# A change to a kernel

A Trainium2 kernel in Tile. Each change is traced through the code before it is run; then its result is given, and at the end why.

## The inputs

From the reference program:

~~~python
kernel_name = 'mk_adj_resnorm_d4_adj_512_a36b6e'
~~~

The reference program's inputs, by name, type and shape:

~~~text
x: float32 [2708, 512]
adj: float32 [2708, 2708]
L1_gnn_W_sa: float32 [512, 512]
L1_gnn_a_sa: float32 [1, 1024]
L1_gnn_W_gcnb: float32 [512, 512]
L1_gnn_b_gcnb: float32 [512]
L1_gnn_Wa: float32 [1, 1024]
L1_gnn_ba: float32 [1]
L1_gnn_Wb: float32 [1, 1024]
L1_gnn_bb: float32 [1]
L2_gnn_weight: float32 [4, 512, 512]
L3_gnn_W: float32 [512, 512]
L3_gnn_b: float32 [512]
~~~

## The kernel

This version passes the check below. Parts that the changes do not touch are left out, as marked.

~~~python
from contextlib import ExitStack
import concourse.bass as bass
import concourse.tile as tile
from concourse import mybir
from concourse._compat import with_exitstack
from concourse.masks import make_identity
F32 = mybir.dt.float32
BF = mybir.dt.bfloat16
AF = mybir.ActivationFunctionType
ALU = mybir.AluOpType
P = 128
EPS = 1e-5
NH = 1354
KT = 11
RANGES = [(0, 384), (384, 384), (768, 256), (1024, 330)]
RANGES0 = [(768, 256), (0, 384), (384, 384), (1024, 330)]
PLAIN = dict(P1=0, P7=1, P5=2, P6=3, P4=4, P3=5, P2=6)
FIRST = [("11", "B11", "a"), ("12", "B21", "a"), ("11", "B12", "b"), ("12", "B22", "b"),
# ... lines 19 to 29 stand in the diff
    nc = tc.nc
    N, D = x.shape
    NT = 2 * KT
    DC = D // P
    HD = D // 2
    assert N == 2 * NH and D == 512
    const = ctx.enter_context(tc.tile_pool(name="const", bufs=1))
    feat = ctx.enter_context(tc.tile_pool(name="feat", bufs=1))
    pool = ctx.enter_context(tc.tile_pool(name="pool", bufs=1))
    small = ctx.enter_context(tc.tile_pool(name="small", bufs=6))
    psum = ctx.enter_context(tc.tile_pool(name="psum", bufs=1, space=bass.MemoryType.PSUM))
    dram = ctx.enter_context(tc.tile_pool(name="dram", bufs=1, space=bass.MemoryType.DRAM))
    ident = const.tile([P, P], F32, name="ident")
# ... lines 43 to 54 left out
    gate = const.tile([P, NT, 2], F32, name="gate")
    rcol = const.tile([P, NT, 2], F32, name="rcol")
    rdeg = const.tile([P, NT], F32, name="rdeg")
    wab_sb = const.tile([P, 2 * DC, 2], F32, name="wab_sb")
# ... lines 59 to 73 stand in the diff
        return pool.tile([P, 384], F32, name=nm, tag="ring", bufs=RING)
    def tmp(nm):
        return pool.tile([P, 384], F32, name=nm, tag="tmp", bufs=NTMP)
    def trans(nm):
        return pool.tile([P, 384], F32, name=nm, tag="ring", bufs=RING)
    def nat(nm):
        return pool.tile([P, D], F32, name=nm, tag="nat", bufs=6)
    def mask_tile():
        return pool.tile([P, 384], BF, name="mask", tag="mask", bufs=6)
    def bank(nm, shape=None):
        return psum.tile(shape or [P, D], F32, name=nm, tag="x", bufs=8)
    events = []
# ... lines 86 to 136 stand in the diff
        q = x_source(src, k)[("B11", "B12", "B21", "B22").index(s)]
        t = b12_tile(k) if s == "B12" else new_x(s, k)
        eng.dma_start(out=t[:w], in_=q)
    def next_x(base, src, sums=0.95, halves=-0.25):
        q = nc.gpsimd
        for k in range(KT):
            f = k / KT
            if (k * P) < RANGES[-1][0]:
# ... lines 145 to 148 left out
                at(base - 0.85 + f, lambda k=k: x_load(src, k, "B21", q))
                at(base + 0.1 + f, lambda k=k: x_last(k))
            else:
                at(base + halves + 0.05 * (k - 8), lambda k=k: x_load(src, k, "B22", q))
# ... lines 153 to 173 stand in the diff
            pb = base + 7 * r - plain
            ph = PLAIN
            ks = range(nk)
            def load(ij, k, R0=R0, n=n, r=r, plain=plain):
                hi, hj = int(ij[0]) - 1, int(ij[1]) - 1
                w = wt(k)
# ... lines 180 to 196 stand in the diff
            def comb(dst, a, b, op, k, n=n, r=r, R0=R0):
                w = wt(k)
# ... lines 199 to 204 stand in the diff
            cw = {"s3": 0.3, "s1": 1.25, "s2": 2.1, "s4": 4.3}
            pw = {ij: (p + 0.3, f) for ij, (p, f) in when.items()}
            if plain:
                when = {"11": (-4.0, 0.2), "12": (-3.8, 0.2), "21": (-2.4, 0.4), "22": (-1.6, 0.4)}
                pw = {"11": (-0.9, 0.6), "12": (-0.3, 0.6), "21": (3.3, 0.9), "22": (4.1, 0.9)}
# ... lines 210 to 217 stand in the diff
                f = 0.75 * k / nk
                at(pb + cw["s3"] + f, lambda k=k, comb=comb: comb("s3", "11", "21", ALU.subtract, k))
                at(pb + cw["s1"] + f, lambda k=k, comb=comb: comb("21", "21", "22", ALU.add, k))
                at(pb + cw["s2"] + f, lambda k=k, comb=comb: comb("11", "21", "11", ALU.subtract, k))
                at(pb + cw["s4"] + f, lambda k=k, comb=comb: comb("11", "12", "11", ALU.subtract, k))
            B = {}
            def step(p, k, k0, k1, B=B, n=n, r=r):
                home, start = {"P1": ("u", 1), "P6": ("u", 0), "P7": ("c", 1), "P4": ("c", 0), "P5": ("d", 1),
                               "P3": ("d", 0), "P2": ("a", 1)}[p]
                w = wt(k)
                for c in range(2):
                    if k == k0 and start:
                        B[home, c] = bank("acc" + home)
                    nc.tensor.matmul(B[home, c][:, :n], X[STAT[p], k][:w, c * P : (c + 1) * P],
                                     A[r, MOV[p], k][:w, :n], start=bool(start and k == k0), stop=k == k1,
                                     skip_group_check=True)
            def plain_step(i, k, B=B, n=n, r=r):
                ij, st, home = FIRST[i]
# ... lines 236 to 241 left out
            if plain:
                for i in range(8):
                    for k in ks:
                        at(pb + i + k / nk, lambda i=i, k=k, step=plain_step: step(i, k))
            for p, i in ph.items() if not plain else ():
# ... lines 247 to 253 stand in the diff
                    at(pb + pos[k], lambda p=p, k=k, step=step, o=order: step(p, k, o[0], o[-1]))
            T = {}
            C = {}
# ... lines 257 to 260 left out
            def add(nm, t, other, h, e, T=T, B=B, C=C, n=n):
                for c in range(2):
                    o = B[other, c] if len(other) == 1 else T[other, c]
                    d = T[t, c] if nm == t else tmp(nm)
                    nc.vector.tensor_tensor(d[:, :n], T[t, c][:, :n], o[:, :n], ALU.add)
                    T[nm, c] = d
                    if h is not None:
                        C[h, 2 * e + c] = d
# ... lines 269 to 293 left out
    def layernorm(dsts, y, w, on_scalar=False):
        st = small.tile([P, 6], F32, name="st")
# ... lines 296 to 303 left out
        for d, c0, c1 in dsts:
# ... lines 305 to 308 left out
    def targets(t, direct, nm):
        if direct:
            k = t % KT
            return [(new_x("B11", k), 0, HD), (b12_tile(k), HD, D)]
        o = nat(nm)
        return [(o, 0, D)]
    def store(dst, dsts, w):
        for d, c0, c1 in dsts:
            nc.gpsimd.dma_start(out=dst[:, c0:c1], in_=d[:w])
    def cols(dsts, c):
        for d, c0, c1 in dsts:
            if c0 <= c * P < c1:
                return d[:, c * P - c0 : (c + 1) * P - c0]
    def untranspose(C, h, lo, w):
        ps = bank("ps_n")
        for c in range(DC):
            nc.tensor.transpose(ps[:w, c * P : (c + 1) * P], C[h, c][:, lo : lo + w], ident)
        return ps
    def transposed(dsts, w):
        ps = bank("ps_t", [P, DC, P])
        for c in range(DC):
            nc.tensor.transpose(ps[:, c, :w], cols(dsts, c)[:w], ident[:w, :w])
        t = pool.tile([P, DC, P], F32, name="xT", tag="xT", bufs=2)
        nc.scalar.copy(t[:, :, :w], ps[:, :, :w])
        return t
# ... lines 334 to 347 stand in the diff
    V = {}
    def tiles_of(R0, n):
# ... lines 350 to 356 stand in the diff
    def count_mask(R0, n, h, i, t=None, on_vector=False):
        w = wt(i % KT)
        t = cnt.pop((R0, h, i)) if t is None else t
# ... lines 360 to 374 left out
    def count_row(R0, n, h):
        ts = tiles_of(R0, n)
        r = small.tile([P, 2, 4], F32, name="r", bufs=2)
        ps = cnt.pop(h)
# ... lines 379 to 385 left out
    def spread_row(R0, n, h):
        r = cnt.pop((R0, h))
        pr = bank("pr")
        for j, q in enumerate(tiles_of(R0, n)):
# ... lines 390 to 400 stand in the diff
    def prep0(r, R0, n, h, hj, k, a):
        w = wt(k)
        t = trans("s")
        nc.vector.scalar_tensor_tensor(t[:w, :n], a[:w, :n], 0.0, row[R0, h][:w, :n], ALU.is_gt, ALU.mult)
        nc.vector.tensor_tensor(a[:w, :n], a[:w, :n], t[:w, :n], ALU.add)
    def run_sums(R0, n, h, after, quarters=True):
        ps = bank("rs", [P, 4])
# ... lines 408 to 411 left out
        ts = list(range(R0 // P, (R0 + n + P - 1) // P))
# ... lines 413 to 444 left out
    def done0(p0, dp, last, R0, n, h, C, tiles):
        for i, (t, lo, w) in enumerate(tiles):
            got = {}
            def a(t=t, got=got):
                got["x"] = fetch(X0[t])
            def b(t=t, lo=lo, w=w, got=got):
                ps = untranspose(C, h, lo, w)
                y = got["x"]
                nc.vector.scalar_tensor_tensor(y[:w], ps[:w], rd[t][:w], y[:w], ALU.mult, ALU.add)
                o = targets(t, last and not h, "o")
                layernorm(o, y, w, not last)
                store(X1[t], o, w)
            p = p0 + dp * i
# ... lines 458 to 464 stand in the diff
        for n in range(2):
            v = nat("va")
            nc.scalar.dma_start(out=v, in_=bcast(a_sa[:, n * D : (n + 1) * D], D))
            for c in range(DC):
                nc.vector.scalar_tensor_tensor(y, ws[c], 1.0, v, ALU.mult, ALU.mult,
# ... lines 470 to 484 stand in the diff
    for k in range(KT):
        f = k / KT
        at(-5.0 + f, lambda k=k: x0_load(k, "B11"))
        at(-4.5 + 0.3 * f, lambda k=k: x0_load(k, "B21"))
        at(-4.0 + 0.3 * f, lambda k=k: x0_load(k, "B12"))
        at(-3.0 + 0.3 * f, lambda k=k: x0_load(k, "B22"))
# ... lines 491 to 517 stand in the diff
            nc.vector.tensor_scalar(gate_x[:, q, j], sc[:, q, 2 + j], bab_sb[:, j : j + 1], None, ALU.add)
        s01 = small.tile([P, 4], F32, name="s01", bufs=2)
        nc.vector.tensor_scalar(s01[:, :m], sc[:, q, 0], 0.01, None, ALU.mult)
# ... lines 521 to 527 left out
    got1 = {}
    i = 0
    for R0, n in RANGES:
        for h in (1, 0):
# ... lines 532 to 541 stand in the diff
            h = int(ij[0]) - 1
# ... lines 543 to 549 stand in the diff
                nc.vector.scalar_tensor_tensor(d[:w, :n], a[:w, :n], 0.0, d[:w, :n], ALU.not_equal, ALU.add)
        for ij, p in (("11", -0.6), ("21", 0.05), ("22", 1.05), ("12", 3.6)):
            for k in range(KT):
                at(pb + p + 0.8 * k / KT, lambda ij=ij, k=k: tally(ij, k))
        def end(h):
            d = deg.pop((R0, h))
            ps = bank("ds", [P, 4])
            for i, q in enumerate(ts):
                wq = wt(q)
                nc.tensor.matmul(ps[:wq, i : i + 1], d[:, q * P - R0 : q * P - R0 + wq], ones_f, start=True, stop=True)
            for i, q in enumerate(ts):
                wq = wt(q)
# ... lines 562 to 568 stand in the diff
        for i, (t, lo, w) in enumerate(tiles):
            def b(t=t, lo=lo, w=w):
                pz = bank("pz", [P, 2])
                for c in range(DC):
                    nc.tensor.matmul(pz[:w], C[h, c][:, lo : lo + w], wab_sb[:, c, :], start=c == 0,
                                     stop=c == DC - 1)
                nc.vector.tensor_tensor(gate[:w, t, :], pz[:w], gate_x[:w, t, :], ALU.add)
                nc.scalar.activation(gate[:w, t, :], gate[:w, t, :], AF.Sigmoid)
                px = dense(lambda c: C[h, c][:, lo : lo + w], W[1], w)
                y = nat("y")
                nc.vector.tensor_tensor(y[:w], px[:w], vec[1][:w], ALU.add)
# ... lines 580 to 594 stand in the diff
        t = hj * KT + k
        e, f = trans("e"), trans("f")
        nc.scalar.activation(e[:w, :n], row[R0, h][0][:w, :n], AF.Exp, bias=neg_s[:w, t : t + 1])
        nc.scalar.activation(f[:w, :n], row[R0, h][1][:w, :n], AF.Exp, bias=neg_s01[:w, t : t + 1])
        nc.vector.tensor_tensor(e[:w, :n], e[:w, :n], f[:w, :n], ALU.min)
# ... lines 600 to 606 stand in the diff
            nc.vector.tensor_tensor(o, s, eps_col[:w, t : t + 1], ALU.add)
            nc.vector.reciprocal(o, o)
            nc.vector.tensor_tensor(o, o, gate[:w, t, 0:1], ALU.mult)
# ... lines 610 to 613 left out
    def done2(p0, dp, last, R0, n, h, C, tiles):
        gots = []
        for i, (t, lo, w) in enumerate(tiles):
            got = {}
            gots.append(got)
            def a(t=t, got=got):
                got["xb"] = fetch(XB[t])
            def b(t=t, lo=lo, w=w, got=got):
                px = dense(lambda c: C[h, c][:, lo : lo + w], W[2], w)
                y = got["xb"]
                nc.vector.scalar_tensor_tensor(y[:w], px[:w], rd[t][:w], y[:w], ALU.mult, ALU.add)
            def c(t=t, w=w, got=got):
                nc.scalar.activation(got["xb"][:w], got["xb"][:w], AF.Sigmoid)
            def d(t=t, w=w, got=got):
                got["x1"] = fetch(X1[t])
                y = got["x1"]
                nc.vector.tensor_tensor(y[:w], y[:w], got["xb"][:w], ALU.add)
                layernorm([(y, 0, D)], y, w)
# ... lines 632 to 645 stand in the diff
            q = p0 + g * m + 0.02 + 0.04 * i
            at(p - 0.3, a)
            at(p, b)
            at(q, c)
            at(q + 0.1, d)
# ... lines 651 to 729 stand in the diff
        if p < START:
            strict = len(nc.cur_bb.bb.instructions)
    last = {}
    for n, i in enumerate(list(nc.cur_bb.bb.instructions)[:3 * strict]):
        if i.engine in last:
            tc.add_manual_dep(i, last[i.engine].name,
# ... lines 736 to 739 left out
def kernel(x, adj, L1_gnn_W_sa, L1_gnn_a_sa, L1_gnn_W_gcnb, L1_gnn_b_gcnb, L1_gnn_Wa, L1_gnn_ba, L1_gnn_Wb,
# ... lines 741 to 761 left out
    for name, a in host.items():
        a = np.ascontiguousarray(a)
        arrays[f"in_{name}"] = a
        args.append(nc.dram_tensor(f"in_{name}", a.shape, mybir.dt.from_np(a.dtype), kind="ExternalInput").ap())
    args.append(nc.dram_tensor("out_0", host["x"].shape, F32, kind="ExternalOutput").ap())
# ... lines 767 to 770 left out
~~~

## The check

Each version is built for the chip and then run in the instruction-level simulator with its race detector on. The run must end, and the outputs must be finite and agree with the reference within bounds. A version can fail by a data race, a semaphore race, a deadlock, NaN or inf, wrong values, a read of memory that it has not written, or a refusal by the build. The simulator fills memory that was never written with NaN and refuses most reads of bytes that still belong to an earlier tile. Tile gives a tile its slot at its first write; tiles of one tag take their slots in the order in which the code first writes them, while other ready work may be reordered; a deadlock over slots is found when the kernel is built.

## Change 1, to the kernel above

~~~diff
--- before.py
+++ after.py
@@ -19,11 +19,18 @@
          ("21", "B11", "c"), ("22", "B21", "c"), ("21", "B12", "d"), ("22", "B22", "d")]
 STAT = dict(P1="B11", P7="T3", P5="T1", P6="T2", P2="B21", P4="T4", P3="B22")
 MOV = dict(P1="11", P7="s3", P5="21", P6="11", P2="12", P4="22", P3="11")
-RING = 42
+RING = 38
+NTMP = 17
+RANGES2 = [(0, 338), (676, 339)]
+ORDER2 = [["Q3", "Q2", "Q1", "Q6", "Q5", "Q7", "Q4"], ["Q1", "Q6", "Q7", "Q5", "Q4", "Q3", "Q2"]]
+OPS2 = dict(Q1=("11", "B11"), Q2=("12", "B21"), Q3=("s4", "B22"), Q4=("22", "T4"), Q5=("s1", "T1"),
+            Q6=("s2", "T2"), Q7=("s3", "T3"))
+K2 = 5
+SETS = ["B11", "B21", "B22", "T1", "T2", "T3", "T4"]
 START = 5.0
-NTMP = 9
 def wt(k):
     return min(P, NH - k * P) if k < KT else P
+HOME = [("A", 0), ("A", 1), ("A", 2), ("B", 0), ("B", 1), ("C", 0), ("C", 1), ("C", 2), ("D", 0), ("D", 1), ("R", 0)]
 @with_exitstack
 def gnn_kernel(ctx: ExitStack, tc: tile.TileContext, x, adjT, w_sa, a_sa, w_gcn, b_gcn, wab, bab, w_hop, w_out,
                b_out, out):
@@ -59,15 +66,24 @@
     bab_sb = const.tile([P, 2], F32, name="bab_sb")
     vmat = const.tile([P, DC, 4], F32, name="vmat")
     sc = const.tile([P, NT, 4], F32, name="sc")
-    nc.vector.memset(sc, 0.0)
+    sc2 = const.tile([P, NT, 2, 4], F32, name="sc2")
+    nc.vector.memset(sc2, 0.0)
     def feature(nm):
         return [dram.tile([wt(t % KT), D], F32, name=f"{nm}{t}", tag=f"{nm}{t}") for t in range(NT)]
     X1, XB, X2, Y0, Y1, Y2, X3 = (feature(nm) for nm in ("X1_", "XB_", "X2_", "Y0_", "Y1_", "Y2_", "X3_"))
     X0 = [x[h * NH + k * P : h * NH + k * P + wt(k), :] for h in range(2) for k in range(KT)]
     OUT = [out[h * NH + k * P : h * NH + k * P + wt(k), :] for h in range(2) for k in range(KT)]
-    X2T, X3T, SROW, DROW = ({(R0, h): dram.tile([c, w], F32, name=f"{nm}{R0}_{h}", tag=f"{nm}{R0}_{h}")
-                             for R0, w in RANGES for h in range(2)}
-                            for nm, c in (("X2T", D), ("X3T", D), ("SR", 2), ("DR", 1)))
+    SROW = {(R0, h): dram.tile([2, w], F32, name=f"SR{R0}_{h}", tag=f"SR{R0}_{h}")
+            for R0, w in RANGES for h in range(2)}
+    DROW = [dram.tile([1, NH], F32, name=f"DR{h}", tag=f"DR{h}") for h in range(2)]
+    X2T = {(g, h): dram.tile([D, 2 * n], F32, name=f"X2T{g}_{h}", tag=f"X2T{g}_{h}")
+           for g, (_, n) in enumerate(RANGES2) for h in range(2)}
+    X3T = {(g, h, s): dram.tile([D, n], F32, name=f"X3T{g}_{h}{s}", tag=f"X3T{g}_{h}{s}")
+           for g, (_, n) in enumerate(RANGES2) for h in range(2) for s in range(2)}
+    SUMS = ("s1", "s2", "s3", "s4")
+    SD = {m: dram.tile([NH, NH], F32, name=f"A{m}", tag=f"A{m}") for m in SUMS}
+    SE = {(m, g, s): dram.tile([HD, n], F32, name=f"E{m}{g}{s}", tag=f"E{m}{g}{s}")
+          for m in SUMS for g, (_, n) in enumerate(RANGES2) for s in range(2)}
     def bcast(src, n):
         return bass.AP(tensor=src.tensor, offset=src.offset, ap=[[0, P], [1, n]])
     def ring_tile(nm):
@@ -86,51 +102,46 @@
     def at(pos, fn):
         events.append((pos, len(events), fn))
     X = {}
-    def feat_tile(s, k):
-        if k < KT:
-            return feat.tile([P, HD], F32, name=f"{s}_{k}", tag=f"{s}_{k}")
-        return feat.tile([P, HD], F32, name=f"{s}_{k}", tag=f"e{k}_0")
-    EXT = {"T3": (1, 0), "T1": (1, 1), "T2": (2, 0), "B21": (2, 1), "T4": (3, 0), "B22": (3, 1)}
-    ext = {}
-    def ext_tile(s, k):
-        if s == "B11":
-            return feat.tile([P, HD], F32, name=f"eB{k}", tag=f"eB{k}")
-        i, half = EXT[s]
-        if (k, i) not in ext:
-            ext[k, i] = feat.tile([P, D], F32, name=f"e{k}_{i}", tag=f"e{k}_{i}")
-        return ext[k, i][:, half * HD : (half + 1) * HD]
-    def load_w(src, k):
+    groups = {}
+    def group(s, g):
+        shape = [P, HD] if g == "R" else [P, 3, HD]
+        groups[s, g] = (feat.tile(shape, F32, name=f"{s}{g}", tag=f"{s}{g}"), set())
+    def new_x(s, k):
+        X[s, k] = place(s, *HOME[k])
+        return X[s, k]
+    def place(s, g, i):
+        if (s, g) not in groups or i in groups[s, g][1]:
+            group(s, g)
+        t, used = groups[s, g]
+        used.add(i)
+        return t if g == "R" else t[:, i, :]
+    def spare_part(s, g):
+        return groups[s, g][0][:, 2, :]
+    def load_w(src):
         ts = []
         for c in range(DC):
-            t = feat.tile([P, D], F32, name=f"w{k}_{c}", tag=f"e{k}_{c}")
+            t = feat.tile([P, D], F32, name=f"w_{c}", tag=f"w_{c}")
             nc.scalar.dma_start(out=t, in_=src[c * P : (c + 1) * P, :])
             ts.append(t)
         return ts
-    def new_x(s, k):
-        X[s, k] = feat_tile(s, k) if k < KT else ext_tile(s, k)
-        return X[s, k]
     b12 = {}
     def x_sums(k):
         w = wt(k)
         b = b12.pop(k)
         b11, b22 = X["B11", k], X["B22", k]
-        for d, i, j in (("T1", b, b11), ("T2", b22, "T1"), ("T3", b22, b)):
-            j = X[j, k] if isinstance(j, str) else j
-            o = b if d == "T3" and ("B12", k) in X else new_x(d, k)
-            nc.vector.tensor_tensor(o[:w], i[:w], j[:w], ALU.subtract)
+        nc.vector.tensor_tensor(new_x("T1", k)[:w], b[:w], b11[:w], ALU.subtract)
+        nc.vector.tensor_tensor(new_x("T2", k)[:w], b22[:w], X["T1", k][:w], ALU.subtract)
+        X["T3", k] = b
+        nc.vector.tensor_tensor(b[:w], b22[:w], b[:w], ALU.subtract)
         X.pop(("B12", k), None)
     def x_last(k):
         w = wt(k)
         nc.vector.tensor_tensor(new_x("T4", k)[:w], X["B21", k][:w], X["T2", k][:w], ALU.subtract)
     def b12_tile(k):
-        b12[k] = pool.tile([P, HD], F32, name="b12", tag="b12", bufs=4)
+        b12[k] = place("T3", *HOME[k])
         return b12[k]
     def x_source(src, k):
-        if k < KT:
-            lo, hi = src[k], src[KT + k]
-        else:
-            e = (k - KT) * P
-            lo, hi = src[0][e : e + P, :], src[0][HD + e : HD + e + P, :]
+        lo, hi = src[k], src[KT + k]
         return lo[:, :HD], lo[:, HD:], hi[:, :HD], hi[:, HD:]
     def x_load(src, k, s, eng):
         w = wt(k)
@@ -153,21 +164,40 @@
                 at(base + max(halves, 0.1) + 0.05 * (k - 8), lambda k=k: x_load(src, k, "B21", q))
                 at(base + sums + 0.03 * (k - 8), lambda k=k: x_sums(k))
                 at(base + sums + 0.4 + 0.03 * (k - 8), lambda k=k: x_last(k))
-    def next_ext(base, src):
-        for k in (KT, KT + 1):
-            def go(k=k):
-                ext.clear() if k == KT else None
-                for s in ("B11",):
-                    x_load([src], k, s, nc.scalar)
-            at(base + 0.2, go)
-            def rest(k=k):
-                for s in ("B22", "B12", "B21"):
-                    x_load([src], k, s, nc.scalar)
-                x_sums(k)
-                x_last(k)
-            at(base + 1.05 + 0.2 * (k - KT), rest)
-    def sweep(base, nk, ranges, prep=None, extra=None, done=None, evac=None, ext_src=None, lead=0.0, first=False,
-              late=None, sums=False):
+    def next_x2(base, src, ext_src=None):
+        q = nc.gpsimd
+        last = {k: k >= (RANGES2[1][0] // P) for k in range(KT)}
+        def go(s, ks, late):
+            for k in ks:
+                x_load(src, k, s, q)
+            if late and ext_src is not None:
+                c0 = HD if s in ("B12", "B22") else 0
+                for i, g in enumerate("BD"):
+                    r0 = (HD if s in ("B21", "B22") else 0) + i * P
+                    t = place("T3" if s == "B12" else s, g, 2)
+                    nc.scalar.dma_start(out=t, in_=ext_src[r0 : r0 + P, c0 : c0 + HD])
+        for s, p in (("B22", -1.95), ("B21", 0.02), ("B11", 1.6), ("B12", 1.8)):
+            ks = list(range(KT))
+            if s in ("B11", "B12"):
+                early = [k for k in ks if not last[k]]
+                at(base + (-7.0 if s == "B11" else -5.0), lambda s=s, ks=early: go(s, ks, False))
+                ks = [k for k in ks if last[k]]
+            at(base + p, lambda s=s, ks=ks: go(s, ks, True))
+        def sums(g):
+            i = slice(0, 2 if g in "BD" and ext_src is None else 3)
+            part = lambda t: t[: wt(KT - 1)] if g == "R" else t[:, i, :]
+            for s in ("T1", "T2", "T4"):
+                group(s, g)
+            t = {s: part(groups[s, g][0]) for s in SETS}
+            nc.vector.tensor_tensor(t["T1"], t["T3"], t["B11"], ALU.subtract)
+            nc.vector.tensor_tensor(t["T2"], t["B22"], t["T1"], ALU.subtract)
+            nc.vector.tensor_tensor(t["T3"], t["B22"], t["T3"], ALU.subtract)
+            nc.vector.tensor_tensor(t["T4"], t["B21"], t["T2"], ALU.subtract)
+            for s in ("T1", "T2", "T3", "T4"):
+                groups[s, g][1].update(range(3))
+        for i, g in enumerate("ACBDR"):
+            at(base + 3.2 + 0.5 * i, lambda g=g: sums(g))
+    def sweep(base, nk, ranges, prep=None, extra=None, done=None, first=False, late=None, sums=False, save=False):
         A, spare = {}, {}
         for r, (R0, n) in enumerate(ranges):
             plain = first and r == 0
@@ -180,17 +210,12 @@
                 if plain and ij == "22" and k >= KT - 8:
                     i = k - (KT - 8)
                     if i % 2 == 0:
-                        spare[i // 2] = feat.tile([P, D], F32, name="aw", tag=f"e{KT + 1}_{i // 2}")
+                        spare[i // 2] = feat.tile([P, D], F32, name="aw", tag=f"w_{i // 2}")
                     t = spare[i // 2][:, i % 2 * HD : i % 2 * HD + n]
                 else:
                     t = ring_tile("a" + ij)
-                if k < KT:
-                    j0 = hj * NH + k * P
-                    src = adjT[j0 : j0 + w, hi * NH + R0 : hi * NH + R0 + n]
-                else:
-                    e = hj * HD + (k - KT) * P
-                    src = ext_src[R0, hi][e : e + P, :]
-                nc.sync.dma_start(out=t[:w, :n], in_=src)
+                j0 = hj * NH + k * P
+                nc.sync.dma_start(out=t[:w, :n], in_=adjT[j0 : j0 + w, hi * NH + R0 : hi * NH + R0 + n])
                 A[r, ij, k] = t
             def prepare(ij, k, r=r, R0=R0, n=n):
                 prep(r, R0, n, int(ij[0]) - 1, int(ij[1]) - 1, k, A[r, ij, k])
@@ -199,6 +224,9 @@
                 if dst == "s3":
                     A[r, "s3", k] = ring_tile("s3")
                 nc.vector.tensor_tensor(A[r, dst, k][:w, :n], A[r, a, k][:w, :n], A[r, b, k][:w, :n], op)
+                if save:
+                    m = dst if dst == "s3" else {("21", "21"): "s1", ("11", "21"): "s2", ("11", "12"): "s4"}[dst, a]
+                    nc.gpsimd.dma_start(out=SD[m][k * P : k * P + w, R0 : R0 + n], in_=A[r, dst, k][:w, :n])
                 if sums and (dst, a) in (("21", "21"), ("11", "12")):
                     add_run(R0, int(dst == "21"), n, w, A[r, dst, k])
             when = {"11": (-1.0, 1.0), "21": (-0.4, 1.0), "22": (0.75, 0.8), "12": (3.2, 1.0)}
@@ -210,8 +238,8 @@
             for ij in ("11", "21", "22", "12"):
                 for k in ks:
                     p, f = when[ij]
-                    at(pb + p - lead + f * k / nk, lambda ij=ij, k=k, load=load: load(ij, k))
-                    if prep is not None and k < KT:
+                    at(pb + p + f * k / nk, lambda ij=ij, k=k, load=load: load(ij, k))
+                    if prep is not None:
                         p, f = pw[ij]
                         at(pb + p + f * k / nk, lambda ij=ij, k=k, prepare=prepare: prepare(ij, k))
             for k in ks if not plain else ():
@@ -247,7 +275,7 @@
                 order = list(ks)
                 pos = {k: i + k / nk for k in ks}
                 if p == "P1" and r == 0 and late is not None:
-                    order = [k for k in ks if not 8 <= k < KT] + [8, 9, 10]
+                    order = list(range(8)) + [8, 9, 10]
                     pos.update({k: i + j / nk for j, k in enumerate(order)})
                     pos.update({k: i + late + 0.05 * (k - 8) for k in (8, 9, 10)})
                 for k in ks:
@@ -334,14 +362,17 @@
     def dense(lhs, wts, w):
         ps = bank("ps_d")
         for c in range(DC):
-            nc.tensor.matmul(ps[:w], lhs(c), wts[c], start=c == 0, stop=c == DC - 1)
+            for n in range(len(wts) // DC):
+                r = wts[c] if len(wts) == DC else wts[2 * c + n]
+                o = ps[:w] if len(wts) == DC else ps[:w, n * HD : (n + 1) * HD]
+                nc.tensor.matmul(o, lhs(c), r, start=c == 0 and n == 0, stop=c == DC - 1, skip_group_check=True)
         return ps
     def fetch(src, nm="ld"):
         t = nat(nm)
         nc.sync.dma_start(out=t[: src.shape[0]], in_=src)
         return t
-    def store_T(dst, xT, lo, w):
-        nc.gpsimd.dma_start(out=dst[:, lo : lo + w].rearrange("(c p) i -> p c i", p=P), in_=xT[:, :, :w])
+    def store_T(dst, xT):
+        nc.gpsimd.dma_start(out=dst.rearrange("(c p) i -> p c i", p=P), in_=xT)
     S = [28.0 * s for s in range(8)]
     row, run, rd = {}, {}, {}
     cnt = {}
@@ -350,7 +381,7 @@
         return list(range(R0 // P, (R0 + n + P - 1) // P))
     def count_load(R0, n, h, i):
         w = wt(i % KT)
-        t = pool.tile([P, 384], F32, name="cl", tag="cl", bufs=4)
+        t = tmp("cl")
         j0 = (i // KT) * NH + (i % KT) * P
         nc.gpsimd.dma_start(out=t[:w, :n], in_=adjT[j0 : j0 + w, h * NH + R0 : h * NH + R0 + n])
         cnt[R0, h, i] = t
@@ -390,11 +421,11 @@
             w = wt(q)
             nc.tensor.transpose(pr[:, q * P - R0 : q * P - R0 + w], r[:w, 1, j : j + 1].to_broadcast([w, P]),
                                 ident[:w, :w])
-        row[R0, h] = ring_tile("row")
+        row[R0, h] = tmp("row")
         nc.scalar.copy(row[R0, h][:, :n], pr[:, :n])
     def add_run(R0, h, n, w, t):
         if (R0, h) not in run:
-            run[R0, h] = ring_tile("run")
+            run[R0, h] = tmp("run")
             nc.vector.tensor_copy(run[R0, h][:, :n], t[:, :n])
         else:
             nc.vector.tensor_tensor(run[R0, h][:w, :n], run[R0, h][:w, :n], t[:w, :n], ALU.add)
@@ -458,7 +489,7 @@
             at(p - 0.3, a)
             at(p, b)
     def start0():
-        ws = load_w(w_sa, KT)
+        ws = load_w(w_sa)
         nc.scalar.dma_start(out=wab_sb, in_=wab)
         nc.scalar.dma_start(out=bab_sb, in_=bcast(bab, 2))
         y = nat("vy")
@@ -470,15 +501,9 @@
                                                accum_out=vmat[:, c, n : n + 1])
         for c in range(DC):
             nc.vector.tensor_copy(vmat[:, c, 2:4], wab_sb[:, DC + c, :])
-    def spread_v(j):
-        ps = bank("pv")
-        for c in range(DC):
-            nc.tensor.transpose(ps[:, c * P : (c + 1) * P], vmat[:, c, j : j + 1].to_broadcast([P, P]), ident)
-        V[j] = feat.tile([P, D], F32, name=f"V{j}", tag=f"e{KT + 1}_{j}")
-        nc.scalar.copy(V[j], ps)
     def x0_load(k, s):
         if s == "B12":
-            X["B12", k] = b12[k] = X["T3", k] = feat_tile("T3", k)
+            X["B12", k] = b12_tile(k)
             nc.sync.dma_start(out=b12[k][: wt(k)], in_=x_source(X0, k)[1])
         else:
             x_load(X0, k, s, nc.scalar if s == "B11" else nc.sync)
@@ -491,27 +516,37 @@
         at(6.2 + 0.9 * f, lambda k=k: x_sums(k))
         at(7.5 + f, lambda k=k: x_last(k))
     at(9.3, start0)
-    for j in range(4):
-        at(11.2 + 0.4 * j, lambda j=j: spread_v(j))
     sweep(S[0], KT, RANGES0, prep=prep0, extra=extra0, done=done0, first=True, sums=True)
     next_x(S[1], X1)
     W = {}
     vec = {}
     def start1():
-        W[1] = load_w(w_gcn, KT)
+        W[1] = load_w(w_gcn)
         vec[1] = const.tile([P, D], F32, name="vec", tag="vec")
         nc.scalar.dma_start(out=vec[1], in_=bcast(b_gcn, D))
     at(S[1] - 1.0, start1)
     deg = {}
+    def spread_v():
+        homes = [spare_part(s, "B") for s in SETS] + [spare_part("B22", "D")]
+        for j in range(4):
+            ps = bank("pv")
+            for c in range(DC):
+                nc.tensor.transpose(ps[:, c * P : (c + 1) * P], vmat[:, c, j : j + 1].to_broadcast([P, P]), ident)
+            for e in range(2):
+                V[j, e] = homes[2 * j + e]
+                nc.scalar.copy(V[j, e], ps[:, e * HD : (e + 1) * HD])
+    at(S[1] + 0.5, spread_v)
     def score(t, w, got):
         x1 = got[t]
         junk = nat("vy")
         for j in range(4):
-            nc.vector.scalar_tensor_tensor(junk[:w], x1[:w], 1.0, V[j][:w], ALU.mult, ALU.mult,
-                                           accum_out=sc[:w, t, j : j + 1])
+            for e in range(2):
+                nc.vector.scalar_tensor_tensor(junk[:w, :HD], x1[:w, e * HD : (e + 1) * HD], 1.0, V[j, e][:w],
+                                               ALU.mult, ALU.mult, accum_out=sc2[:w, t, e, j : j + 1])
     def scores_end(R0, h, ts):
         q = slice(h * KT + ts[0], h * KT + ts[-1] + 1)
         m = len(ts)
+        nc.vector.tensor_tensor(sc[:, q, :], sc2[:, q, 0, :], sc2[:, q, 1, :], ALU.add)
         nc.vector.tensor_scalar(neg_s[:, q], sc[:, q, 1], -1.0, None, ALU.mult)
         nc.vector.tensor_scalar(neg_s01[:, q], sc[:, q, 1], -0.01, None, ALU.mult)
         for j in range(2):
@@ -532,10 +567,10 @@
             for k in tiles_of(R0, n):
                 def go(t=h * KT + k):
                     got1[t] = fetch(X1[t])
-                at(S[1] + 0.2 + i, go)
-                at(S[1] + 0.6 + i, lambda t=h * KT + k, w=wt(k): score(t, w, got1))
+                at(S[1] + 0.7 + 0.95 * i, go)
+                at(S[1] + 1.1 + 0.95 * i, lambda t=h * KT + k, w=wt(k): score(t, w, got1))
                 i += 1
-            at(S[1] + 0.62 + i - 1, lambda R0=R0, h=h, ts=tiles_of(R0, n): scores_end(R0, h, ts))
+            at(S[1] + 1.12 + 0.95 * (i - 1), lambda R0=R0, h=h, ts=tiles_of(R0, n): scores_end(R0, h, ts))
     def extra1(pb, r, R0, n, A):
         ts = tiles_of(R0, n)
         def tally(ij, k):
@@ -543,7 +578,7 @@
             w = wt(k)
             a = A[r, ij, k]
             if (R0, h) not in deg:
-                deg[R0, h] = d = ring_tile("deg")
+                deg[R0, h] = d = tmp("deg")
                 nc.vector.tensor_scalar(d[:w, :n], a[:w, :n], 0.0, None, ALU.not_equal)
             else:
                 d = deg[R0, h]
@@ -562,7 +597,7 @@
                 o = rdeg[:wq, h * KT + q : h * KT + q + 1]
                 nc.vector.tensor_scalar(o, ps[:wq, i : i + 1], 1.0, None, ALU.max)
                 nc.vector.reciprocal(o, o)
-                nc.gpsimd.dma_start(out=DROW[R0, h][0:1, q * P - R0 : q * P - R0 + wq].rearrange("a i -> i a"), in_=o)
+                nc.gpsimd.dma_start(out=DROW[h][0:1, q * P : q * P + wq].rearrange("a i -> i a"), in_=o)
         at(pb + 2.6, lambda: end(1))
         at(pb + 5.2, lambda: end(0))
     def done1(p0, dp, last, R0, n, h, C, tiles):
@@ -580,15 +615,17 @@
                 nc.scalar.mul(y[:w], y[:w], gate[:w, t, 1:2])
                 nc.gpsimd.dma_start(out=XB[t], in_=y[:w])
             at(p0 + dp * i, b)
-    sweep(S[1], KT, RANGES, extra=extra1, done=done1, late=0.85)
+    sweep(S[1], KT, RANGES, extra=extra1, done=done1, late=0.85, save=True)
     eps_col = const.tile([P, NT], F32, name="eps_col")
     def start2():
-        W[2] = load_w(w_sa, KT + 1)
         nc.scalar.activation(eps_col, g_col, AF.Exp)
         nc.vector.tensor_scalar(eps_col, eps_col, 1e-5, None, ALU.mult)
     at(S[2] - 1.9, start2)
     def start2b():
-        W[3] = load_w(w_hop[3], KT)
+        W[3] = load_w(w_hop[3])
+        W[2] = [spare_part(s, g) for s in ("T1", "T2", "T3", "T4") for g in "BD"]
+        for i, t in enumerate(W[2]):
+            nc.scalar.dma_start(out=t, in_=w_sa[i // 2 * P : (i // 2 + 1) * P, i % 2 * HD : (i % 2 + 1) * HD])
     at(S[2] + 2.5, start2b)
     def prep2(r, R0, n, h, hj, k, a):
         w = wt(k)
@@ -600,7 +637,7 @@
         nc.vector.scalar_tensor_tensor(a[:w, :n], a[:w, :n], 0.0, e[:w, :n], ALU.not_equal, ALU.mult)
     def extra2(pb, r, R0, n, A):
         def rows(h):
-            row[R0, h] = [ring_tile("row") for _ in range(2)]
+            row[R0, h] = [tmp("row") for _ in range(2)]
             for m in range(2):
                 nc.sync.dma_start(out=row[R0, h][m][:, :n], in_=bcast(SROW[R0, h][m : m + 1, :], n))
         def share(o, s, t, w):
@@ -632,14 +669,16 @@
                 nc.gpsimd.dma_start(out=X2[t], in_=y[:w])
             def e(lo=lo, w=w, got=got):
                 xT = transposed([(got["x1"], 0, D)], w)
-                store_T(X2T[R0, h], xT, lo, w)
+                for g, (i0, m) in enumerate(RANGES2):
+                    c0, c1 = max(R0 + lo, i0), min(R0 + lo + w, i0 + 2 * m)
+                    if c0 < c1:
+                        store_T(X2T[g, h][:, c0 - i0 : c1 - i0], xT[:, :, c0 - R0 - lo : c1 - R0 - lo])
                 got["xT"] = xT
             def f(t=t, w=w, got=got):
                 ps = dense(lambda c: got["xT"][:, c, :w], W[3], w)
-                o = targets(t, last and not h, "y0")
-                for tl, c0, c1 in o:
-                    nc.scalar.copy(tl[:w], ps[:w, c0:c1])
-                store(Y0[t], o, w)
+                o = nat("y0")
+                nc.scalar.copy(o[:w], ps[:w])
+                nc.gpsimd.dma_start(out=Y0[t], in_=o[:w])
             m = len(tiles)
             g = min(dp, 0.28)
             p = p0 + g * i
@@ -651,79 +690,224 @@
             at(q + 0.32 + 0.6 * dp * i, e)
             at(q + 0.5 + 0.6 * dp * i, f)
     sweep(S[2], KT, RANGES, prep=prep2, extra=extra2, done=done2, sums=True)
+    def split(h, r0, w):
+        out = []
+        r = r0
+        while r < r0 + w:
+            k = r // P
+            m = min(r0 + w, (k + 1) * P) - r
+            out.append((h * KT + k, r - k * P, r - r0, m))
+            r += m
+        return out
+    def store2(dst, o, h, r0, w):
+        for t, a, b, m in split(h, r0, w):
+            nc.gpsimd.dma_start(out=dst[t][a : a + m, :], in_=o[b : b + m, :])
+    def fetch2(src, h, r0, w):
+        o = nat("ld")
+        for t, a, b, m in split(h, r0, w):
+            nc.sync.dma_start(out=o[b : b + m, :], in_=src[t][a : a + m, :])
+        return o
+    def ext_sums(g):
+        n = RANGES2[g][1]
+        for s in range(2):
+            for q in range(2):
+                E = {}
+                for ij in ("11", "21", "22", "12"):
+                    E[ij] = ring_tile("a" + ij)
+                    e = (int(ij[1]) - 1) * HD + q * P
+                    nc.sync.dma_start(out=E[ij][:, :n], in_=X2T[g, int(ij[0]) - 1][e : e + P, s * n : (s + 1) * n])
+                E["s3"] = ring_tile("s3")
+                for m, o, a, b, op in (("s3", "s3", "11", "21", ALU.subtract), ("s1", "21", "21", "22", ALU.add),
+                                       ("s2", "11", "21", "11", ALU.subtract), ("s4", "12", "12", "11", ALU.subtract)):
+                    nc.vector.tensor_tensor(E[o][:, :n], E[a][:, :n], E[b][:, :n], op)
+                    nc.gpsimd.dma_start(out=SE[m, g, s][q * P : (q + 1) * P, :], in_=E[o][:, :n])
+    def sweep2(base, ext, done, extra=None):
+        nk = K2 + ext
+        u = 2 / 7
+        for g, (i0, n) in enumerate(RANGES2):
+            Q, C = {}, {}
+            for j, m in enumerate(ORDER2[g]):
+                b = base + 14 * g + 2 * j
+                op, st = OPS2[m]
+                Z, T, B = {}, {}, {}
+                def load(p, q, k, op=op, Z=Z, g=g, i0=i0, n=n):
+                    Z[p, q, k] = t = ring_tile("z")
+                    hi, hj = (None, None) if op[0] == "s" else (int(op[0]) - 1, int(op[1]) - 1)
+                    w = wt(KT - 1) if q == 2 else P
+                    if k < K2:
+                        r0, c0 = (q * K2 + k) * P, i0 + p * n
+                        src = SD[op] if hi is None else adjT[hj * NH : (hj + 1) * NH, hi * NH : (hi + 1) * NH]
+                        src = src[r0 : r0 + w, c0 : c0 + n]
+                    elif hi is None:
+                        src = SE[op, g, p][q * P : (q + 1) * P, :]
+                    else:
+                        src = X2T[g, hi][hj * HD + q * P : hj * HD + (q + 1) * P, p * n : (p + 1) * n]
+                    nc.sync.dma_start(out=t[:w, :n], in_=src)
+                for p, q, pos, f in ((0, 0, -3.0, 1.0), (1, 0, -2.5, 1.0), (1, 1, -1.3, 0.9), (0, 1, 1.6, 0.9)):
+                    for k in range(nk):
+                        at(b + u * (pos + f * k / nk), lambda p=p, q=q, k=k, f=load: f(p, q, k))
+                for p in (1, 0):
+                    at(b + u * (2.6 - 0.1 * p), lambda p=p, f=load: f(p, 2, 0))
+                def comb(o, x, y, op, k, Z=Z, n=n):
+                    if o == "s3":
+                        Z["s3", k] = ring_tile("s3")
+                    d = Z["s3", k] if o == "s3" else Z[o + (k,)]
+                    nc.vector.tensor_tensor(d[:, :n], Z[x + (k,)][:, :n], Z[y + (k,)][:, :n], op)
+                for o, x, y, op_, pos in (("s3", (0, 0), (1, 0), ALU.subtract, -0.5), ((1, 0), (1, 0), (1, 1), ALU.add, 0.6),
+                                          ((0, 0), (1, 0), (0, 0), ALU.subtract, 1.5),
+                                          ((0, 0), (0, 1), (0, 0), ALU.subtract, 4.05)):
+                    for k in range(nk):
+                        at(b + u * (pos + 0.8 * k / nk), lambda a=(o, x, y, op_, k), f=comb: f(*a))
+                def tsum(nm, x, y, T=T, st=st, nk=nk):
+                    for i in range(2):
+                        kk = min(3, nk - 3 * i)
+                        def get(v):
+                            if v[0] == "t":
+                                return T[v, i].rearrange("p (k d) -> p k d", d=P)[:, :kk, :]
+                            t = groups[st, "ABCD"[2 * (int(v[1]) - 1) + i]][0]
+                            c = int(v[2]) - 1
+                            return t[:, :kk, c * P : (c + 1) * P]
+                        T[nm, i] = ring_tile("t")
+                        nc.vector.tensor_tensor(get(nm), get(x), get(y), ALU.subtract)
+                for nm, x, y, pos in (("t3", "b22", "b12", -0.9), ("t1", "b12", "b11", 0.1), ("t2", "b22", "t1", 0.9),
+                                      ("t4", "b21", "t2", 1.9)):
+                    at(b + u * pos, lambda a=(nm, x, y), f=tsum: f(*a))
+                def stat(v, k, T=T, st=st):
+                    i, kk = k // 3, k % 3
+                    if v[0] == "t":
+                        return T[v, i][:, kk * P : (kk + 1) * P]
+                    c = int(v[2]) - 1
+                    return groups[st, "ABCD"[2 * (int(v[1]) - 1) + i]][0][:, kk, c * P : (c + 1) * P]
+                def step(i, v, z, home, start, k, B=B, Z=Z, stat=stat, n=n, nk=nk):
+                    if start and k == 0:
+                        B[home] = bank("acc" + home)
+                    a = Z["s3", k] if z == "s3" else Z[z + (k,)]
+                    nc.tensor.matmul(B[home][:, :n], stat(v, k), a[:, :n], start=bool(start and k == 0),
+                                     stop=k == nk - 1, skip_group_check=True)
+                def rest(home, p, c, B=B, Z=Z, st=st, n=n):
+                    w = wt(KT - 1)
+                    nc.tensor.matmul(B[home][:, :n], groups[st, "R"][0][:w, c * P : (c + 1) * P], Z[p, 2, 0][:w, :n],
+                                     start=False, stop=True, skip_group_check=True)
+                for i, (v, z, home, start) in enumerate((
+                        ("b11", (0, 0), "u", 1), ("t3", "s3", "c", 1), ("t1", (1, 0), "d", 1), ("t2", (0, 0), "u", 0),
+                        ("t4", (1, 1), "c", 0), ("b22", (0, 0), "d", 0), ("b21", (0, 1), "a", 1))):
+                    for k in range(nk):
+                        at(b + u * (i + k / nk), lambda a=(i, v, z, home, start, k), f=step: f(*a))
+                for home, p, c, pos in (("c", 1, 0, 4.5), ("u", 1, 1, 4.7), ("d", 0, 1, 5.5), ("a", 0, 0, 6.5)):
+                    at(b + u * pos, lambda a=(home, p, c), f=rest: f(*a))
+                src, dst = {(0, "Q6"): ("Q1", "Q1"), (0, "Q4"): ("Q1", "Q1"), (1, "Q6"): ("Q1", "U"), (1, "Q7"): ("U", "V"),
+                            (1, "Q4"): ("V", "V"), (1, "Q3"): ("U", "U"), (1, "Q2"): ("Q1", "Q1")}.get((g, m), (None, m))
+                def leave(p, c, home, first, B=B, Q=Q, src=src, dst=dst, n=n):
+                    if not first:
+                        s_, d = Q[dst, p, c], Q[dst, p, c]
+                    elif src is None:
+                        Q[dst, p, c] = tmp("q")
+                        nc.scalar.copy(Q[dst, p, c][:, :n], B[home][:, :n])
+                        return
+                    else:
+                        s_ = Q[src, p, c]
+                        d = s_ if dst == src else tmp("q")
+                        Q[dst, p, c] = d
+                    nc.vector.tensor_tensor(d[:, :n], s_[:, :n], B[home][:, :n], ALU.add)
+                for p, c, home, first, pos in ((0, 0, "u", 1, 1.02), (1, 1, "c", 1, 2.02), (1, 1, "d", 0, 3.02),
+                                               (1, 0, "u", 1, 4.02), (0, 1, "u", 1, 4.03), (1, 1, "u", 0, 4.9),
+                                               (1, 0, "c", 0, 5.02), (0, 1, "d", 0, 6.02), (0, 0, "a", 0, 7.02)):
+                    at(b + u * pos, lambda a=(p, c, home, first), f=leave: f(*a))
+                after = {(0, "Q1"): [("Q2", "Q1")], (0, "Q5"): [("Q5", "Q1"), ("Q3", "Q5")],
+                         (0, "Q7"): [("Q5", "Q7"), ("Q1", "Q7")],
+                         (1, "Q5"): [("U", "Q5"), ("Q5", "V")]}.get((g, m), [])
+                def add(x, y, p, c, Q=Q, n=n):
+                    nc.vector.tensor_tensor(Q[x, p, c][:, :n], Q[x, p, c][:, :n], Q[y, p, c][:, :n], ALU.add)
+                for p, c, pos in ((1, 1, 5.1), (1, 0, 5.2), (0, 1, 6.2), (0, 0, 7.1)):
+                    for i, (x, y) in enumerate(after):
+                        at(b + u * (pos + 0.05 * i), lambda a=(x, y, p, c), f=add: f(*a))
+                fin = {(0, "Q5"): (0, "Q2", "Q3"), (0, "Q4"): (1, "Q1", "Q5"), (1, "Q4"): (1, "V", "Q5"),
+                       (1, "Q2"): (0, "Q1", "U")}.get((g, m))
+                if fin is not None:
+                    h, lo_, hi_ = fin
+                    def cc(s, c, Q=Q, lo_=lo_, hi_=hi_):
+                        return Q[hi_ if c >= 2 else lo_, s, c % 2]
+                    tiles = [(s, lo, min(P, n - lo)) for s in range(2) for lo in range(0, n, P)]
+                    done(b + 2.1, 0.15 if (g, h) != (1, 0) else 0.12, g, i0, n, h, cc, tiles)
+            if extra is not None:
+                extra(base + 14 * g, g, i0, n)
+    def untranspose2(cc, s, lo, w):
+        ps = bank("ps_n")
+        for c in range(DC):
+            nc.tensor.transpose(ps[:w, c * P : (c + 1) * P], cc(s, c)[:, lo : lo + w], ident)
+        return ps
+    at(S[2] + 20.0, lambda: ext_sums(0))
+    at(S[3] + 5.0, lambda: ext_sums(1))
     def hop_done(dst):
-        def done(p0, dp, last, R0, n, h, C, tiles):
-            for i, (t, lo, w) in enumerate(tiles):
-                def b(t=t, lo=lo, w=w):
-                    ps = untranspose(C, h, lo, w)
-                    o = targets(t, last and not h, "y")
-                    for tl, c0, c1 in o:
-                        nc.scalar.copy(tl[:w], ps[:w, c0:c1])
-                    store(dst[t], o, w)
+        def done(p0, dp, g, i0, n, h, cc, tiles):
+            for i, (s, lo, w) in enumerate(tiles):
+                def b(s=s, lo=lo, w=w):
+                    ps = untranspose2(cc, s, lo, w)
+                    o = nat("y")
+                    nc.scalar.copy(o[:w], ps[:w])
+                    store2(dst, o, h, i0 + s * n + lo, w)
                 at(p0 + dp * i, b)
         return done
-    def done5(p0, dp, last, R0, n, h, C, tiles):
-        for i, (t, lo, w) in enumerate(tiles):
+    def done5(p0, dp, g, i0, n, h, cc, tiles):
+        for i, (s, lo, w) in enumerate(tiles):
             got = {}
-            def a(t=t, got=got):
-                got["x"] = fetch(X2[t])
-            def b(t=t, lo=lo, w=w, got=got):
-                ps = untranspose(C, h, lo, w)
+            r0 = i0 + s * n + lo
+            def a(r0=r0, w=w, got=got):
+                got["x"] = fetch2(X2, h, r0, w)
+            def b(s=s, lo=lo, w=w, r0=r0, got=got):
+                ps = untranspose2(cc, s, lo, w)
                 y = got["x"]
                 nc.vector.tensor_tensor(y[:w], ps[:w], y[:w], ALU.add)
-                o = targets(t, last and not h, "o")
-                layernorm(o, y, w)
-                store(X3[t], o, w)
+                o = nat("o")
+                layernorm([(o, 0, D)], y, w, True)
+                store2(X3, o, h, r0, w)
                 got["o"] = o
-            def c(lo=lo, w=w, got=got):
-                store_T(X3T[R0, h], transposed(got["o"], w), lo, w)
+            def c(s=s, lo=lo, w=w, got=got):
+                store_T(X3T[g, h, s][:, lo : lo + w], transposed([(got["o"], 0, D)], w)[:, :, :w])
             p = p0 + dp * i
             at(p - 0.3, a)
             at(p, b)
             at(p + 0.5, c)
     for s, hop, src, done in ((3, 2, Y0, hop_done(Y1)), (4, 1, Y1, hop_done(Y2)), (5, 0, Y2, done5)):
-        next_x(S[s], src, *((1.3, 0.3) if s == 3 else (0.95, -0.25)))
-        next_ext(S[s], w_hop[hop])
-        sweep(S[s], KT + 2, RANGES, done=done, ext_src=X2T, late=1.4 if s == 3 else 0.85)
-    next_x(S[6], X3)
+        next_x2(S[s], src, w_hop[hop])
+        sweep2(S[s], 1, done)
+    next_x2(S[6], X3)
     def start6():
-        W[6] = load_w(w_out, KT)
+        W[6] = load_w(w_out)
         vec[6] = const.tile([P, D], F32, name="vec", tag="vec")
         nc.scalar.dma_start(out=vec[6], in_=bcast(b_out, D))
     at(S[6] + 2.0, start6)
-    def extra6(pb, r, R0, n, A):
-        def rows(h):
-            row[R0, h] = ring_tile("row")
-            nc.sync.dma_start(out=row[R0, h][:, :n], in_=bcast(DROW[R0, h], n))
-        for h in range(2):
-            at(pb + 3.0, lambda h=h: rows(h))
-    def done6(p0, dp, last, R0, n, h, C, tiles):
-        def pre(c):
-            t = trans("x3T")
-            nc.sync.dma_start(out=t[:, :n], in_=X3T[R0, h][c * P : (c + 1) * P, :])
-            y = C[h, c]
+    def done6(p0, dp, g, i0, n, h, cc, tiles):
+        def rows(s):
+            row[g, h, s] = ring_tile("row")
+            nc.sync.dma_start(out=row[g, h, s][:, :n], in_=bcast(DROW[h][0:1, i0 + s * n : i0 + (s + 1) * n], n))
+        def pre(s, c):
+            t = ring_tile("x3T")
+            nc.sync.dma_start(out=t[:, :n], in_=X3T[g, h, s][c * P : (c + 1) * P, :])
+            y = cc(s, c)
             nc.vector.tensor_tensor(y[:, :n], y[:, :n], t[:, :n], ALU.add)
-            nc.vector.tensor_tensor(y[:, :n], y[:, :n], row[R0, h][:, :n], ALU.mult)
+            nc.vector.tensor_tensor(y[:, :n], y[:, :n], row[g, h, s][:, :n], ALU.mult)
             nc.vector.tensor_tensor(y[:, :n], y[:, :n], t[:, :n], ALU.add)
-        order = (2, 3, 0, 1)
-        early = {(1, 2): -0.95, (1, 3): -0.9, (0, 2): -1.05, (0, 3): -1.0}
-        for j, c in enumerate(order):
-            at(p0 + early.get((h, c), 0.01 * j), lambda c=c: pre(c))
-        for i, (t, lo, w) in enumerate(tiles):
+        for s in range(2):
+            at(p0 - 0.6, lambda s=s: rows(s))
+            for c in range(DC):
+                at(p0 + 0.4 * s + 0.05 * c, lambda s=s, c=c: pre(s, c))
+        for i, (s, lo, w) in enumerate(tiles):
             got = {}
-            def a(t=t, got=got):
-                got["x"] = fetch(X3[t])
-            def b(t=t, lo=lo, w=w, got=got):
-                px = dense(lambda c: C[h, c][:, lo : lo + w], W[6], w)
+            r0 = i0 + s * n + lo
+            def a(r0=r0, w=w, got=got):
+                got["x"] = fetch2(X3, h, r0, w)
+            def b(s=s, lo=lo, w=w, r0=r0, got=got):
+                px = dense(lambda c: cc(s, c)[:, lo : lo + w], W[6], w)
                 y = nat("y")
                 nc.vector.tensor_tensor(y[:w], px[:w], vec[6][:w], ALU.add)
                 nc.vector.scalar_tensor_tensor(y[:w], y[:w], 0.0, got["x"][:w], ALU.max, ALU.add)
-                layernorm([(y, 0, D)], y, w)
-                nc.sync.dma_start(out=OUT[t], in_=y[:w])
-            p = p0 + 0.2 + dp * i
+                layernorm([(y, 0, D)], y, w, True)
+                nc.sync.dma_start(out=out[h * NH + r0 : h * NH + r0 + w, :], in_=y[:w])
+            p = p0 + 0.4 + (0.25 if dp > 0.13 else 0.15) * i
             at(p - 0.3, a)
             at(p, b)
-    sweep(S[6], KT, RANGES, extra=extra6, done=done6, late=0.85)
+    sweep2(S[6], 0, done6)
     strict = 0
     for p, _, fn in sorted(events, key=lambda e: e[:2]):
         fn()
~~~

### Trace

1. Hunks in order.
 - Constants: `RING` 42→38, `NTMP` 9→17, new `RANGES2`, `ORDER2`, `OPS2`, `HOME`.
 - `sc2` is added. The DRAM tensors `SD`, `SE`, `X2T`, `X3T`, `DROW` are new or reshaped.
 - X blocks become members of grouped tiles `[P,3,HD]` through `place`, with weight tags `w_{c}`. `b12` moves into the T3 groups.
 - `next_x2` replaces `next_x` and `next_ext` for S[3] to S[6].
 - `sweep` loses its ext part and gains `save`, which stores combinations to `SD`.
 - `dense` takes half-width weights. `cl`, `run`, `deg` and the `row` tiles outside `done6` move to tag `tmp`.
 - `V` goes to spare group parts; `score` works in halves.
 - `W[2]` goes to spare parts of T1 to T4.
 - `done2` stores X2T by range.
 - `sweep2`, `ext_sums`, `hop_done`, `done5` and `done6` are rewritten.

2. Space. The old pools are feat 78848+16384+2048 = 97280, ring 64512, tmp 13824, cl 6144, b12 4096, nat 12288, mask 4608, xT 4096, which sum to 206848. The new ones are feat 7×(4×3072+1024) = 93184, w 8192, ring 58368, tmp 26112, nat 12288, mask 4608, xT 4096, which sum to 206848. Equal. `sc2` adds 22·2·4·4 = 704 bytes. The SBUF page gives about 208 KiB, leaving about 6,000 for const and small. The printed const tiles take about 4.0 KiB plus 704, and lines 43 to 54 are left out, so the total cannot be formed exactly. No overflow is shown.

3. Geometry of the two-level product. 676 + 2·339 = 1354, so the ranges cover NH. Rows: q=0 gives 0..639, q=1 gives 640..1279, and `load(p, 2, 0)` gives 1280 with w=74. `HOME` puts k=0..4 in A, B, k=5..9 in C, D and k=10 in R. With nk=6, `stat` for k=5 takes i=1, kk=2, the ext part of B or D. With nk=5, `kk = min(3, 2)` keeps out the unwritten part. SBUF slices partition from dim 0 only. Moving width is at most 339 fp32, within one bank. These close.

4. Saved sums. `comb("21","21","22")` maps to s1, `("11","21","11")` to s2, `("11","12","11")` to s4, and s3 by name. Every range and every k of S[1] is saved, so SD is complete before S[3]. `ext_sums(0)` runs at S[2]+20 = 76 and reads X2T for columns 0..675, which come from tiles 0 to 5 of ranges 0 and 1. Range 1 ends its sweep at S[2]+14, and the done2 events follow within a few units. `done` call positions are partly left out; nothing printed puts them after 76.

5. `dense` with halves: `start=c == 0 and n == 0`. At c=0, n=1 the bits for columns 256..511 were cleared by the first matmul's zero region (whole 2 KiB bank × written quadrants, PSUM page), so it overwrites. Later c accumulate. Sound.

6. V in spare parts. At S[1]+0.5, T4 group B exists already, since `x_last(3)` is at 0.37 and `x_last(4)` at 0.46. B22 group D came at -0.25. Scores end near S[1]+21.1, before the `W[2]` loads at S[2]+2.5. Closes.

7. W[2] takes T3 group B at S[2]+2.5. The next T3 group B is created by the early B12 load at S[3]-5 = 79, while done2 of the last range still reads W[2][4] afterwards. Does this cycle? The new tile's first write waits for release of the old one, which follows all its readers. Its own readers start at S[3]+4.2 in `sums`, and done2 needs none of them. Other ready work may pass, so it waits without a cycle.

8. Early loads of `next_x2(S[3], Y0)`. The lines are `at(base + (-7.0 if s == "B11" else -5.0), ...)` and early ks = those with k < 676//128 = 5, that is 0..4. For B11 the position is 84-7 = 77.0. `x_load` does `new_x(s, k)`, and `new_x` does `X[s, k] = place(s, *HOME[k])`. So at 77.0 the Python dictionary entries X["B11",0..4] are replaced by new tiles filled from Y0.

9. Who reads X["B11",k] from 77.0 on? `sweep(S[2])` has four ranges. For r=3, `pb = base + 7 * r - plain` = 56+21 = 77, and `PLAIN` has P1=0 with STAT P1="B11". The steps stand at `pb + pos[k]`, with `pos = {k: i + k / nk}`: k=0 at 77.0, k=1 at 77.09, k=2 at 77.18, k=3 at 77.27, k=4 at 77.36, k=10 at 77.91. The `late` shift applies only for r == 0. `step` looks up `X[STAT[p], k]` when the event runs, not when it is registered.

10. Order of the tie. Events sort by `e[:2]`, position then registration number. `sweep(S[2], ...)` is called before `next_x2(S[3], ...)`, so P1 k=0 goes first at 77.0 and reads the old tile. Next `go("B11", 0..4)` replaces five entries. Then P1 k=1..4 of range (1024, 330) take their stationary operand from the new B11 tiles, which hold Y0[k][:, :256] instead of the S[2] features.

11. Could this be a hazard fault instead? The new B11 group A waits for readers of the old one, the last being P1 k=0, already emitted. P1 k=1..4 then depend on DMAs written by the same tile, so they are ordered. Y0[0..4] belong to ranges 0 and 1 of S[2], which finish around S[2]+14 plus a few units, so those rows are stored by 77 and do not depend on range 3. No cycle, no NaN, no race appears: the data are finite and simply of another matrix.

12. Do the other sets escape? T3 early is at 79.0; P7 of r=3 runs 78.0 to 78.91, done before. B22 at 84-1.95 = 82.05: P3=5 runs 82.0 to 82.91 and reads X["B22",k]. k=0 is at 82.0, and k=1..10 at 82.09 onwards. `go("B22", all)` at 82.05 replaces X["B22",0..10] before P3 k=1..10. That is the same fault again, now with all eleven blocks and Y0 rows of the h=1 half up to k=10. Those include range 3's own Y0[KT+8..10]; h=1 in P-home terms leaves from banks c, u, d, of which d needs P3. So the order against these Y0 writes may be worse (a read emitted before its write), but it comes later than step 10's.

13. Between sweep2 stages: Q1 of g=1 runs at base+14 to 16, B11 reload at base+21; Q3 ends at 25.95, reload of B22 at 26.05. The offsets suit sweep2 as predecessor, not the seven-step `sweep` before S[3].

14. Re-examine step 12's second part. Y0[KT+8..10] of range 3 is written by done2 events around S[3], while the B22 load is emitted at 82.05. If so, those DRAM bytes are read before their write in emission order, so unwritten DRAM could enter as NaN. The exact done2 position for r=3 stands in left-out lines. `x_load` of "B22" is for `hi[:, HD:]` of tiles KT+8..KT+10, and done2 needs C[1,·], complete only after r=3's sums. P4 and P3 (i=4, 5) feed it, so `f` cannot come before about 82. This makes an unwritten read a serious competitor. However, T4 and P3 use d, while h=1 might complete at P4/P3's end.

15. Weighing. X["B11"] and X["B22"] are replaced while the last range of S[2] still reads them by name; this is certain on every schedule. It gives finite wrong features for rows 1024..1353 of both halves. The unwritten-Y0 read depends on left-out positions; if it holds, it would show as an unwritten read or NaN. The forecast is failure, wrong values most likely, with unwritten memory next.

Verdict before the run: it gives wrong values (chance of passing: 14 in 100).

### Result

The version produced NaN or inf.

~~~text
NonfiniteError: Y0_19_182 has 32768 nan elements, 100%
~~~

## Trying a fix

Step 14 found it: Y0_19 is Y0[KT+8], and 32768 = 128·256 is the block B22 fetches at 82.05. Steps 10 and 12 share its root: the `next_x2` offsets suit `sweep2`, not `sweep(S[2])`. Starting S[3] onwards later mends B11 and B22 together.

~~~diff
--- before.py
+++ after.py
@@ -374,5 +374,5 @@
     def store_T(dst, xT):
         nc.gpsimd.dma_start(out=dst.rearrange("(c p) i -> p c i", p=P), in_=xT)
-    S = [28.0 * s for s in range(8)]
+    S = [28.0 * s + 3.0 * (s > 2) for s in range(8)]
     row, run, rd = {}, {}, {}
     cnt = {}
~~~

B11 reloads at 80, after P1 ends near 77.91; T3 at 82, after P7; B22 at 85.05, after P3. The passing version read Y0[19..21] from 84.3 to 84.4 at unchanged done2 offsets, so these rows should be stored. Sweep2 stages stay 28 apart and no tile grows. Less overlap with S[2] should ease the slots. A fault in the two-level product, hidden until now, is the main risk. Chance of passing: 66 in 100.

The patched version passed the check.

The run confirms that the reads now follow their stores; it was not made on a chip. The patch cures the fault: the data exist when they are fetched. It gives up three units of the overlap between S[2] and S[3], more than B11 alone needed, and keeps the rest of the change. The name `X["B21"]` did not need the shift: its load stood at 84.02 and P2's last lookup is at 83.91. Whether that load's rows of `Y0[19..21]` were stored by 84.02 rests on left-out lines. No other printed place asks for the same mend.

## Why change 1 failed

Tile takes its dependencies from the order in which the code emits accesses, and here that is the sorted event positions. A load emitted before the store that fills its source does not wait for it. The change moves the B22 loads of `Y0[KT+8..10]` to 82.05, before their stores. Until then `next_x(S[3], ...)` with 0.3 as `halves` read these blocks from 84.3 to 84.4. By emission order a chip would be harmed too, since it would compute with stale DRAM bytes.

The trace in hindsight. Step 14 reached the real place but left it open on the done2 position, and step 15 ranked the finite fault first. A wrong stationary block is noticed only by a comparison of values, while this unwritten read stops at the read itself, so the NaN is met first. Step 11's "no NaN" holds only for the B11 load.

Steps 12 and 14 say that P3 bears on the h=1 result. In the analogous `leave` table of `sweep2`, P3's part goes to (0, 1); the entries of h=1 take d at 3.02, before P3, and their last part is c with P4, at 5.02. Step 14 also says that T4 and P3 use d, but T4 is the block of P4, whose home is c. The exact done2 positions stand in left-out lines. The kernel before the change passes, so the stores of `Y0[KT+8..10]` are emitted no later than its reads at 84.3 to 84.4, and the patched load at 85.05 follows them. Step 15 calls the replaced B22 features finite, but blocks 8 to 10 of that load come from range 3's own rows, and the run shows block 8 unwritten. Step 2's 4.0 KiB is too high: the printed const tiles other than `sc2` add up to about 3.5 KiB.

The second fault, X["B11"] replaced at 77.0 under P1 k=1..4 and X["B22"] at 82.05 under P3, follows from the code but no run isolates it. The patched version lacks it: B11 is replaced at 80, after P1's 77.91, and B22 at 85.05, after P3's 82.91.

To carry over. When loads of the next stage are moved earlier in a position-sorted event list, compare each block's read position with the position of the last store that fills it, for the last range's tiles first. Then compare it with the last lookup of the name it replaces.
